# Vision transformer block with patch embedding, masked attention and routed experts

A Trainium2 kernel in raw Bass, and a series of changes to it. Each change is traced through the code, then its result is given.

The kernel embeds the patches of 16 images, runs one masked attention layer over pairs of images, and then a feed-forward layer in which each of 8 experts picks 10 tokens per image. Rows are handled in 6 groups of up to 114. The tensor engine does projections, transposes, gathers, expert layers and scatters into eight PSUM banks. The scalar and vector engines empty those banks into SBUF, while expert weights are loaded into four rotating buffers. Each engine runs its own straight list of calls, and only counting semaphores such as `gather_ps`, `gather_dve`, `k_done` and `ob_done` order the reuse of a bank or buffer across engines.

## The inputs

The reference program's inputs, by name, type and shape:

~~~text
x: float32 [16, 3, 96, 96]
cls_tok: float32 [1, 1, 256]
L0_tok_W_lin: float32 [256, 768]
L0_tok_b_lin: float32 [256]
L0_tok_class_token: float32 [1, 1, 256]
L0_tok_position_embeddings: float32 [1, 37, 256]
L0_attn_Wq: float32 [16, 16]
L0_attn_Wk: float32 [16, 16]
L0_attn_Wv: float32 [16, 16]
L0_attn_Wu: float32 [256, 256]
L0_attn_bu: float32 [256]
L0_ffn_router_w: float32 [8, 256]
L0_ffn_w1: float32 [8, 256, 1024]
L0_ffn_b1: float32 [8, 1024]
L0_ffn_w2: float32 [8, 1024, 256]
L0_ffn_b2: float32 [8, 256]
~~~

## The kernel

This version passes the check below. Parts that the changes do not touch are left out, as marked.

~~~python
from contextlib import ExitStack
import concourse.bass as bass
from concourse import mybir
B, C_IN, IMG, PATCH = 16, 3, 96, 16
D, HEADS, HC = 256, 16, 16
NPATCH = (IMG // PATCH) ** 2
S = NPATCH + 2
TOK = B * S
F = C_IN * PATCH * PATCH
KF = F // 128
E, HID = 8, 1024
NH = HID // 128
CAP = max(1, int(S * 2.0 / E) + 1)
SLOTS = B * CAP
GB = 3
GT = GB * S
G = -(-B // GB)
GTP = G * GT
PAIRS = B // 2
UNITS = G // 2
QW = 64
POS = 18
TRIPLES = POS // 3
VC = HC + 1
NBUF = 4
MASKED = -1e30
WARM, WARM_UP = 512, 2
SETS = ((0, G // 2), (G // 2, G))
SET_ROWS = [(min(b * GB, B) - a * GB) * E for a, b in SETS]
SLOTS_A = SETS[0][1] * GB * CAP
C_ID, C_KM, C_M3, C_PAT, C_ZM, C_D38, C_LM, C_E8, C_I64 = 0, 128, 132, 148, 178, 181, 219, 231, 239
C_CM = C_I64 + 64
C_END = C_CM + 8 * S
def rows(g):
    return min(GT, TOK - g * GT)
def pics(g):
    return min(GB, B - g * GB)
def unit_rows(u):
    return min(2 * GT, TOK - 2 * GT * u)
def pair_needs(g):
    return min(PAIRS, (GB * (g + 1) + 1) // 2)
def tower(nc, xp, wl, rows_a, rows_b, bd, wu, bu, rw, w1, b1, w2, b2, consts, out):
    fp32, bf16 = mybir.dt.float32, mybir.dt.bfloat16
    ALU, ACT, AX = mybir.AluOpType, mybir.ActivationFunctionType, mybir.AxisListType
    with ExitStack() as ctx:
        def sb(name, shape, dt=fp32):
            return ctx.enter_context(nc.sbuf_tensor(name, shape, dt))
        def sem(name):
            return ctx.enter_context(nc.semaphore(name))
        const = sb("const", [128, C_END])
        ident = const[:, C_ID:C_ID + 128]
        constb = sb("constb", [128, C_END - C_E8], bf16)
        e8b = constb[:, 0:8]
# ... lines 54 to 62 left out
        rws = sb("rws", [128, 2, E])
        b1s = sb("b1s", [128, E * NH])
        b2s = sb("b2s", [128, E * 2])
        w1s = sb("w1s", [128, NBUF, 2, HID])
        w2s = sb("w2s", [128, NBUF, NH, D])
        h = sb("h", [128, G, D])
        hb = sb("hb", [128, G, D])
# ... lines 70 to 109 left out
        selg = shared[:, G * E * GB * CAP:2 * G * E * GB * CAP].rearrange("p (g s) -> p g s", g=G)
        tokT = sb("tokT", [128, 2, E, SLOTS])
        gT = km[:].rearrange("p c m t -> p (c m t)")[:, 0:2 * NH * SLOTS].rearrange("p (b k s) -> p b k s", b=2, k=NH)
        yeT = xps[:, 0:2 * E * SLOTS].rearrange("p (c q s) -> p c q s", c=2, q=2)
# ... lines 114 to 116 left out
        bank = [ctx.enter_context(nc.psum_tensor(f"bank{i}", [128, 512], fp32)) for i in range(8)]
        S_BANK, V_BANK, P_BANK, Y_BANK = (0, 1), 2, (3, 4), 5
        WARM_BANK = 0
        PATCH_BANK = (6, 7, 6, 7, 6, 7)
        T_BANK = ((2, 3, 4, 5, 6, 7), (7, 7, 7, 1, 6, 7))
        Q_BANK, K_BANK = (0, 6, 6), (1, 7, 7)
        O_BANK = (6, 6, 6, 6, 6, 7)
        LOGIT_BANK, LOGIT_COL = (7, 5), 256
        ROUTE_BANK = 2
        GATHER_BANK = (0, 1, 3, 6, 2, 5)
        F1_BANK, F2_BANK = (0, 1, 3, 4), (2, 5)
        GATE_BANK = (7, 6, 7)
        YQ_BANK = ((5, 6) * (G // 2), (0, 1, 3, 4, 6, 7))
        SC_BANK = ((2, 7) * (G // 2), (2, 5, 0, 1, 2, 5))
# ... lines 131 to 146 left out
        (h_done, stats_done, mv_done, ve_done, nt_done, rstd_done, xn_done, km_done, vb_done, mx_done, sub_done,
         rs_done, y_done, soft_done, lsh_done, sc_done, z_done, topk_done, lall_done, sel_done, sgt_done, ye_done,
         ob_done, gather_dve, yq_dve) = (
            sem(n) for n in ("h_done", "stats_done", "mv_done", "ve_done", "nt_done", "rstd_done", "xn_done",
                             "km_done", "vb_done", "mx_done", "sub_done", "rs_done", "y_done", "soft_done",
                             "lsh_done", "sc_done", "z_done", "topk_done", "lall_done", "sel_done", "sgt_done",
                             "ye_done", "ob_done", "gather_dve", "yq_dve"))
        (ln_done, r0_done, xnt_done, q_done, k_done, exp_done, pt_done, yt_done, lex_done, gather_act,
         gelu_done, yq_act) = (
            sem(n) for n in ("ln_done", "r0_done", "xnt_done", "q_done", "k_done", "exp_done", "pt_done", "yt_done",
                             "lex_done", "gather_act", "gelu_done", "yq_act"))
        stored = sem("stored")
        def f1_count(e):
            return 3 * NH - 1 if e == 0 else NH * (e + 2)
        block = ctx.enter_context(nc.Block())
        @block.sync
        def _(sp):
# ... lines 164 to 169 left out
            sp.dma_start(rws[:], rw).then_inc(in_rw, 16)
            sp.dma_start(b1s[:], b1).then_inc(in_b, 16)
            sp.dma_start(b2s[:], b2).then_inc(in_b, 16)
            for e in range(E):
                if e >= NBUF:
                    sp.wait_ge(f1_ps, f1_count(e - NBUF))
                sp.dma_start(w1s[:, e % NBUF, :, :], w1[e, :, :, :]).then_inc(in_w1[e % NBUF], 16)
                if e >= NBUF:
                    sp.wait_ge(f2_ps, 2 * (e - NBUF + 1))
                sp.dma_start(w2s[:, e % NBUF, :, :], w2[e, :, :, :]).then_inc(in_w2[e % NBUF], 16)
            for g in range(G):
                sp.wait_ge(ob_done, G + g + 1)
                sp.dma_start(out[g * GT:g * GT + rows(g), :], ob[0:rows(g), g, :]).then_inc(stored, 16)
            sp.wait_ge(stored, 16 * G)
# ... lines 184 to 210 left out
        def _(act):
            act.dma_start(xps[:, 0:KF * rows(0)], xp[:, 0:KF * rows(0)]).then_inc(in_xp[0], 16)
            act.dma_start(add_a[:], rows_a).then_inc(in_rows, 16)
            act.dma_start(add_b[:], rows_b).then_inc(in_rows, 16)
            act.dma_start(const[:], consts).then_inc(in_const, 16)
            act.dma_start(bds[:], bd).then_inc(in_bd, 16)
            act.dma_start(bus[:], bu).then_inc(in_bu, 16)
            nc.scalar.preload_act_table_set("natural_log_exp_and_others")
            def first_rstd(g, norm):
                n = rows(g)
                act.wait_ge(ve_done, norm * G + g + 1)
                nc.scalar.activation(lnv[0:n, g:g + 1], ve[0:n, g:g + 1], ACT.Ln).then_inc(ln_done, 1)
                act.wait_ge(ln_done, norm * G + g + 1)
                nc.scalar.activation(r0[0:n, g:g + 1], lnv[0:n, g:g + 1], ACT.Exp, scale=-0.5).then_inc(r0_done, 1)
            def take_xnT(g, norm):
                n, m = rows(g), pics(g)
                act.wait_ge(xnt_ps, norm * G + g + 1)
                src = bank[T_BANK[norm][g]][:, 0:2 * n].rearrange("p (c t) -> p c t", c=2)
                if norm == 0:
                    for c in range(2):
                        nc.scalar.activation(
                            xn3[:, c, g * GB:g * GB + m, :].rearrange("p b (r t) -> p b r t", r=3),
                            src[:, c, :].rearrange("p (b t) -> p b t", t=S).unsqueeze(2).to_broadcast([128, m, 3, S]),
                            ACT.Copy)
                nc.scalar.activation(xnT[:, :, g * GT:g * GT + n], src, ACT.Copy).then_inc(xnt_done, 1)
            def take_qk(u):
                n = unit_rows(u)
                b0 = 2 * GB * u
                if u == 0:
                    act.wait_ge(qpad_ready, 1)
                act.wait_ge(q_ps, u + 1)
                nc.scalar.activation(qT[:, :, b0:b0 + n // S, 0:S],
                                     bank[Q_BANK[u]][:, 0:2 * n].rearrange("p (c b t) -> p c b t", c=2, t=S),
                                     ACT.Copy, scale=0.25).then_inc(q_done, 1)
                act.wait_ge(k_ps, u + 1)
                if u >= 2:
                    act.wait_ge(km_done, 4 * (u - 1))
                nc.scalar.activation(kf[:, u % 2, :, 0:n],
                                     bank[K_BANK[u]][:, 0:2 * n].rearrange("p (c t) -> p c t", c=2),
                                     ACT.Copy).then_inc(k_done, 1)
            def take_pT(p):
                act.wait_ge(pt_ps, p + 1)
                if p >= 2:
                    act.wait_ge(pv_ps, p - 1)
                nc.scalar.activation(pT[0:GT, p % 2, 0:4, :],
                                     bank[P_BANK[0]][0:GT, :].rearrange("p (t n) -> p t n", t=4),
                                     ACT.Copy).then_inc(pt_done, 1)
                nc.scalar.activation(pT[0:GT, p % 2, 4:6, :],
                                     bank[P_BANK[1]][0:GT, 0:256].rearrange("p (t n) -> p t n", t=2),
                                     ACT.Copy).then_inc(pt_done, 1)
            def take_yT(p):
                act.wait_ge(yt_ps, p + 1)
                nc.scalar.activation(
                    yT[:, :, 2 * p * S:2 * (p + 1) * S].rearrange("p c (b t) -> p c b t", b=2),
                    bank[Y_BANK][:, 0:256].rearrange("p (c b t) -> p c b t", c=2, b=2)[:, :, :, 0:S],
                    ACT.Copy).then_inc(yt_done, 1)
            def weights(p):
                act.wait_ge(sub_done, p + 1)
                nc.scalar.activation(pr[:, p % 2, 0:HEADS, :], pr[:, p % 2, 0:HEADS, :], ACT.Exp).then_inc(exp_done, 1)
            def router_exp(k):
                a, b = SETS[k]
                act.wait_ge(lsh_done, k + 1)
                nc.scalar.activation(lex[0:GT, a:b, :], lsh[0:GT, a:b, :], ACT.Exp).then_inc(lex_done, 1)
            def take_tokens(g):
                act.wait_ge(gather_ps, g + 1)
                n = pics(g) * CAP
                nc.scalar.activation(tokT[:, :, :, g * GB * CAP:g * GB * CAP + n],
                                     bank[GATHER_BANK[g]][:, 0:2 * E * n].rearrange("p (c e s) -> p c e s", c=2, e=E),
                                     ACT.Copy).then_inc(gather_act, 1)
            first_rstd(0, 0)
            first_rstd(1, 0)
            first_rstd(2, 0)
            take_xnT(0, 0)
            take_xnT(1, 0)
            first_rstd(3, 0)
            take_qk(0)
            first_rstd(4, 0)
            take_xnT(2, 0)
            take_xnT(3, 0)
            first_rstd(5, 0)
            weights(0)
            take_qk(1)
            take_pT(0)
            weights(1)
            take_xnT(4, 0)
            take_yT(0)
            take_pT(1)
            take_xnT(5, 0)
            weights(2)
            take_qk(2)
            take_yT(1)
            take_pT(2)
            for p in range(3, 7):
                if p >= 4:
                    first_rstd(p - 4, 1)
                weights(p)
                take_yT(p - 1)
                if p >= 4:
                    take_xnT(p - 4, 1)
                take_pT(p)
            weights(7)
            router_exp(0)
            take_pT(7)
            take_yT(6)
            first_rstd(3, 1)
            take_yT(7)
            take_xnT(3, 1)
            first_rstd(4, 1)
            first_rstd(5, 1)
# ... lines 320 to 323 left out
            router_exp(1)
            act.wait_ge(in_b, 32)
            def gelu(e, c, a, b):
                i = chunks[0]
                chunks[0] += 1
                act.wait_ge(f1_ps, i + 1)
                nc.scalar.activation(gT[:, e % 2, c, a:b], bank[F1_BANK[i % 4]][:, 0:b - a], ACT.Gelu,
                                     bias=b1s[:, e * NH + c:e * NH + c + 1]).then_inc(gelu_done, 1)
            chunks = [0]
            for c in range(NH):
                gelu(0, c, 0, SLOTS_A)
            take_tokens(4)
            for c in range(NH):
                gelu(0, c, SLOTS_A, SLOTS)
                gelu(1, c, 0, SLOTS)
            for e in range(2, E):
                act.wait_ge(f2_ps, 2 * (e - 1))
                for c in range(NH):
                    gelu(e, c, 0, SLOTS)
            for g in range(G):
                act.wait_ge(yq_ps, G + g + 1)
                act.wait_ge(sc_ps, g + 1)
                n = 4 * pics(g) * CAP
                nc.scalar.activation(yq[0:n, g, :], bank[YQ_BANK[1][g]][0:n, 0:D], ACT.Copy).then_inc(yq_act, 1)
        @block.vector
        def _(dve):
            def add_rows(g, norm):
                n = rows(g)
                if norm == 0:
                    dve.wait_ge(patch_done, g + 1)
                    dve.wait_ge(rows_ready, 1)
# ... lines 355 to 361 left out
            def row_stats(g, norm):
                n = rows(g)
                dve.wait_ge(h_done, norm * G + g + 1)
                nc.vector.bn_stats(stat[0:n, g, :], h[0:n, g, :]).then_inc(stats_done, 1)
            def mean_var(g, norm):
                n = rows(g)
                dve.wait_ge(stats_done, norm * G + g + 1)
                nc.vector.bn_aggr(mv[0:n, g, :], stat[0:n, g, :]).then_inc(mv_done, 1)
            def var_eps(g, norm):
                n = rows(g)
                dve.wait_ge(mv_done, norm * G + g + 1)
                nc.vector.tensor_scalar(ve[0:n, g:g + 1], mv[0:n, g, 1:2], 1e-5, None, ALU.add).then_inc(ve_done, 1)
            def newton_square(g, norm):
                n = rows(g)
                dve.wait_ge(r0_done, norm * G + g + 1)
                nc.vector.scalar_tensor_tensor(nt[0:n, g, 0:1], r0[0:n, g:g + 1], ve[0:n, g:g + 1], r0[0:n, g:g + 1],
                                               ALU.mult, ALU.mult).then_inc(nt_done, 1)
            def newton_factor(g, norm):
                n = rows(g)
                dve.wait_ge(nt_done, 2 * (norm * G + g) + 1)
                nc.vector.tensor_scalar(nt[0:n, g, 1:2], nt[0:n, g, 0:1], -0.5, 1.5, ALU.mult, ALU.add).then_inc(nt_done, 1)
            def newton_apply(g, norm):
                n = rows(g)
                dve.wait_ge(nt_done, 2 * (norm * G + g) + 2)
                nc.vector.tensor_tensor(rstd[0:n, g:g + 1], r0[0:n, g:g + 1], nt[0:n, g, 1:2], ALU.mult).then_inc(rstd_done, 1)
# ... lines 387 to 397 left out
            def norm_stats(g, norm):
                add_rows(g, norm)
                row_stats(g, norm)
                mean_var(g, norm)
                var_eps(g, norm)
            def norm_apply(g, norm):
                newton_square(g, norm)
                newton_factor(g, norm)
                newton_apply(g, norm)
                normalise(g, norm)
            def spread_k(u):
                n = unit_rows(u)
                t0 = 2 * GT * u
                dve.wait_ge(k_done, u + 1)
                for m in range(4):
                    nc.vector.tensor_scalar(km[:, :, m, t0:t0 + n], kf[:, u % 2, :, 0:n],
                                            const[:, C_KM + m:C_KM + m + 1], None, ALU.mult).then_inc(km_done, 1)
            def subtract_max(p):
                dve.wait_ge(s_ps, p + 1)
                for f in range(2):
                    nc.vector.tensor_reduce(mx[:, p % 2, 8 * f:8 * f + 8],
                                            bank[S_BANK[f]][:, 0:8 * S].rearrange("p (h t) -> p h t", h=8), AX.X,
                                            ALU.max).then_inc(mx_done, 1)
                if p >= 2:
                    dve.wait_ge(pt_ps, p - 1)
                for f in range(2):
                    dve.wait_ge(mx_done, 2 * p + f + 1)
                    last = nc.vector.tensor_tensor(
                        pr[:, p % 2, 8 * f:8 * f + 8, :],
                        bank[S_BANK[f]][:, 0:8 * S].rearrange("p (h t) -> p h t", h=8),
                        mx[:, p % 2, 8 * f:8 * f + 8].unsqueeze(2).to_broadcast([128, 8, S]), ALU.subtract)
                last.then_inc(sub_done, 1)
            def take_v(p):
                dve.wait_ge(v_ps, p + 1)
                if p >= 2:
                    dve.wait_ge(pv_ps, p - 1)
                nc.vector.tensor_tensor(
                    vb[0:GT, p % 2, :, :, 0:HC], bank[V_BANK][0:GT, :].rearrange("p (b h c) -> p b h c", b=2, h=HEADS),
                    const[0:GT, C_M3:C_M3 + HEADS].unsqueeze(1).unsqueeze(3).to_broadcast([GT, 2, HEADS, HC]),
                    ALU.mult).then_inc(vb_done, 1)
            def weight_sums(p):
                dve.wait_ge(pv_ps, p + 1)
                nc.vector.reciprocal(rs[:, p % 2, :], pair_y()[:, :, HC]).then_inc(rs_done, 1)
# ... lines 441 to 447 left out
            def pair_y():
                return bank[Y_BANK][:, 0:HEADS * VC].rearrange("p (h c) -> p h c", h=HEADS)
            def divide(p):
                weight_sums(p)
                divide_y(p)
            def set_logits(k):
                w = SETS[k][1] - SETS[k][0]
                return bank[LOGIT_BANK[k]][0:GT, LOGIT_COL:LOGIT_COL + w * E].rearrange("p (g e) -> p g e", e=E)
            def router_max(k):
                a, b = SETS[k]
                dve.wait_ge(logit_ps, b)
                nc.vector.tensor_reduce(rmax[0:GT, a:b], set_logits(k), AX.X, ALU.max).then_inc(soft_done, 1)
# ... lines 460 to 465 left out
            def router_sum(k):
                a, b = SETS[k]
                dve.wait_ge(lex_done, k + 1)
                nc.vector.tensor_reduce(rsum[0:GT, a:b], lex[0:GT, a:b, :], AX.X, ALU.add).then_inc(soft_done, 1)
            def router_reciprocal(k):
                a, b = SETS[k]
                dve.wait_ge(soft_done, 3 * k + 2)
                nc.vector.reciprocal(rrec[0:GT, a:b], rsum[0:GT, a:b]).then_inc(soft_done, 1)
# ... lines 474 to 491 left out
            TOPK_STEPS = 10
            def best_eight(k):
                r = slice(0, SET_ROWS[k])
                dve.wait_ge(route_ps, k + 1)
                nc.vector.max(top[r, k, 0, :], bank[ROUTE_BANK][r, 0:S]).then_inc(topk_done, 1)
            def without_best_eight(k):
                r = slice(0, SET_ROWS[k])
                dve.wait_ge(topk_done, TOPK_STEPS * k + 1)
                nc.vector.match_replace(rv2[r, k, :], top[r, k, 0, :], bank[ROUTE_BANK][r, 0:S],
                                        -1.0).then_inc(topk_done, 1)
            def next_eight(k):
                r = slice(0, SET_ROWS[k])
                dve.wait_ge(topk_done, TOPK_STEPS * k + 2)
                nc.vector.max(top[r, k, 1, :], rv2[r, k, :]).then_inc(topk_done, 1)
# ... lines 506 to 529 left out
            def slot_numbers(k):
                r = slice(0, SET_ROWS[k])
                dve.wait_ge(topk_done, TOPK_STEPS * k + 9)
                nc.vector.tensor_tensor(slot[r, k, :], cpick[r, k, :], picked[r, k, :], ALU.mult).then_inc(topk_done, 1)
# ... lines 534 to 548 left out
            def take_tokens(g):
                dve.wait_ge(gather_ps, g + 1)
                n = pics(g) * CAP
                nc.vector.tensor_copy(tokT[:, :, :, g * GB * CAP:g * GB * CAP + n],
                                      bank[GATHER_BANK[g]][:, 0:2 * E * n].rearrange("p (c e s) -> p c e s", c=2, e=E)
                                      ).then_inc(gather_dve, 1)
            def take_gates(r):
                dve.wait_ge(sgt_ps, r + 1)
# ... lines 557 to 560 left out
                last.then_inc(sgt_done, 1)
            nc.vector.memset(shared[:, 0:WARM], 0.0).then_inc(warm_ready, 1)
            norm_stats(0, 0)
            norm_stats(1, 0)
# ... lines 565 to 570 left out
            norm_stats(4, 0)
            spread_k(0)
            take_v(0)
            norm_apply(4, 0)
            norm_stats(5, 0)
            subtract_max(0)
            norm_apply(5, 0)
            take_v(1)
            spread_k(1)
            subtract_max(1)
            divide(0)
            take_v(2)
            subtract_max(2)
            divide(1)
            take_v(3)
            spread_k(2)
            for p in range(3, 7):
                subtract_max(p)
                divide(p - 1)
                if p >= 4:
                    norm_apply(p - 4, 1)
                take_v(p + 1)
                if p < 6:
                    norm_stats(p - 3, 1)
            subtract_max(7)
            router_max(0)
            weight_sums(6)
            router_shift(0)
            divide_y(6)
            router_sum(0)
            add_rows(3, 1)
            router_reciprocal(0)
            row_stats(3, 1)
            router_columns(0)
            mean_var(3, 1)
# ... lines 606 to 665 left out
            def take_ye(e):
                for c in range(2):
                    dve.wait_ge(f2_ps, 2 * e + c + 1)
                    bias = b2s[:, 2 * e + c:2 * e + c + 1]
                    full, m, w = (G - 1) * GB * CAP, GB * CAP, pics(G - 1) * CAP
                    nc.vector.tensor_scalar(
                        yeT[:, c, e // 4, 0:4 * full].rearrange("p (g e s) -> p g e s", g=G - 1, e=4)[:, :, e % 4, :],
                        bank[F2_BANK[c]][:, 0:full].rearrange("p (g s) -> p g s", s=m), bias, None, ALU.add)
                    nc.vector.tensor_scalar(yeT[:, c, e // 4, 4 * full + e % 4 * w:4 * full + (e % 4 + 1) * w],
                                            bank[F2_BANK[c]][:, full:SLOTS], bias, None, ALU.add).then_inc(ye_done, 1)
            def add_out(q, g):
                n = rows(g)
                dve.wait_ge(sc_ps, q * G + g + 1)
                if q == 1:
                    dve.wait_ge(ob_done, g + 1)
                nc.vector.tensor_tensor(ob[0:n, g, :], bank[SC_BANK[q][g]][0:n, 0:D],
                                        (h if q == 0 else ob)[0:n, g, :], ALU.add).then_inc(ob_done, 1)
            dve.wait_ge(in_b, 32)
            for e in range(E):
                if e == 4:
                    for g in range(G + 2):
                        if g < G:
                            dve.wait_ge(yq_ps, g + 1)
                            n = 4 * pics(g) * CAP
                            nc.vector.tensor_copy(yq[0:n, g, :], bank[YQ_BANK[0][g]][0:n, 0:D]).then_inc(yq_dve, 1)
                        if g >= 2:
                            add_out(0, g - 2)
                take_ye(e)
            for g in range(G):
                add_out(1, g)
        @block.tensor
        def _(pe):
            def mm(out_, lhsT, rhs, start=True, stop=True, **kw):
                return nc.tensor.matmul(out_, lhsT, rhs, start=start, stop=stop, **kw)
            def warm_up():
                pe.wait_ge(warm_ready, 1)
                for _ in range(WARM_UP):
                    mm(bank[WARM_BANK][:, 0:WARM], shared[:, 0:128], shared[:, 0:WARM])
            def keep_warm(n, free):
                for _ in range(n):
                    mm(bank[free][:, 0:128], ident, ident)
            def patches(g):
                n = rows(g)
                pe.wait_ge(in_xp[g], 16)
                if g >= 2:
                    pe.wait_ge(h_done, g - 1)
                x = xps[:, KF * GT * g:KF * GT * g + KF * n].rearrange("p (k t) -> p k t", k=KF)
                for k in range(KF):
                    if g == 0 and k % 2 == 0:
                        pe.wait_ge(in_wl[k // 2], 16)
                    last = mm(bank[PATCH_BANK[g]][0:n, 0:D], x[:, k, :], wls[:, k, :], k == 0, k == KF - 1)
                last.then_inc(patch_done, 1)
            def transpose_rows(g, norm):
                n = rows(g)
                pe.wait_ge(xn_done, norm * G + g + 1)
                if norm == 0:
                    if g == 0:
                        pe.wait_ge(in_const, 16)
                    if g == 4:
                        pe.wait_ge(q_done, 2)
                    if g == 5:
                        pe.wait_ge(k_done, 2)
                elif g == 0:
                    pe.wait_ge(k_done, UNITS)
                elif g < 3:
                    pe.wait_ge(xnt_done, G + g)
                elif g == 3:
                    pe.wait_ge(sub_done, PAIRS)
                else:
                    pe.wait_ge(h_done, G + g + 1)
                for c in range(2):
                    last = mm(bank[T_BANK[norm][g]][:, c * n:c * n + n], xn[0:n, g, c * 128:c * 128 + 128],
                              ident[0:n, 0:n], is_transpose=True)
                last.then_inc(xnt_ps, 1)
            def project(u, which, dst, done):
                n = unit_rows(u)
                t0 = 2 * GT * u
                pe.wait_ge(xnt_done, 2 * u + 2)
                if u == 1:
                    pe.wait_ge(h_done, 5 + which)
                if u == 0:
                    pe.wait_ge(in_bd, 16)
                for c in range(2):
                    last = mm(bank[dst][:, c * n:c * n + n], bds[:, which, :], xnT[:, c, t0:t0 + n])
                last.then_inc(done, 1)
            def project_q(u):
                project(u, 0, Q_BANK[u], q_ps)
            def project_k(u):
                project(u, 1, K_BANK[u], k_ps)
            def values(p):
                pe.wait_ge(xnt_done, min(G, (2 * p + 1) // GB + 1))
                if p >= 1:
                    pe.wait_ge(vb_done, p)
                for b in range(2):
                    dst = bank[V_BANK][0:GT, b * D:b * D + D].rearrange("p (f c r) -> p c f r", f=2, c=2)
                    for c in range(2):
                        last = mm(dst[:, c, :, :], xn3[:, c, 2 * p + b, :], bds[:, 2, :])
                last.then_inc(v_ps, 1)
            def scores(p):
# ... lines 765 to 771 left out
                for f in range(2):
                    for b in range(2):
                        mm(bank[S_BANK[f]][64 * b:64 * b + 64, 0:8 * S], id64b[64 * f:64 * f + S, :],
                           causalb[64 * f:64 * f + S, :], True, False, skip_group_check=True)
                for c in range(2):
                    for f in range(2):
                        for b in range(2):
                            t = (2 * p + b) * S
                            last = mm(bank[S_BANK[f]][64 * b:64 * b + 64, 4 * S * c:4 * S * (c + 1)],
                                      qT[64 * f:64 * f + 64, c, 2 * p + b, :], km[64 * f:64 * f + 64, c, :, t:t + S],
                                      False, c == 1, skip_group_check=True)
                last.then_inc(s_ps, 1)
            def transpose_weights(p):
                pe.wait_ge(exp_done, p + 1)
                if p == 0:
                    pe.wait_ge(empty_heads_ready, 1)
                    pe.wait_ge(xnt_done, 3)
                else:
                    pe.wait_ge(pt_done, 2 * p)
                for t in range(TRIPLES):
                    last = mm(bank[P_BANK[t // 4]][0:GT, 128 * (t % 4):128 * (t % 4) + 128],
                              pr[:, p % 2, 3 * t:3 * t + 3, :], ident, is_transpose=True)
                last.then_inc(pt_ps, 1)
            def weigh_values(p):
                pe.wait_ge(pt_done, 2 * p + 2)
                pe.wait_ge(vb_done, p + 1)
                if p == 0:
                    pe.wait_ge(ones_ready, 1)
                    pe.wait_ge(xnt_done, 4)
                else:
                    pe.wait_ge(yt_done, p)
                for t in range(TRIPLES):
                    m = min(3, HEADS - 3 * t)
                    for b in range(2):
                        last = mm(bank[Y_BANK][64 * b:64 * b + 64, 3 * t * VC:(3 * t + m) * VC],
                                  pT[0:GT, p % 2, t, 64 * b:64 * b + 64], vb[0:GT, p % 2, b, 3 * t:3 * t + m, :])
                last.then_inc(pv_ps, 1)
            def transpose_y(p):
                pe.wait_ge(y_done, p + 1)
                for c in range(2):
                    last = mm(bank[Y_BANK][:, c * 128:c * 128 + 128], ys[:, p % 2, 8 * c:8 * c + 8, :], ident,
                              is_transpose=True)
                last.then_inc(yt_ps, 1)
            def attention_out(g):
                n = rows(g)
                if g == 0:
                    pe.wait_ge(in_wu, 16)
                    pe.wait_ge(q_done, UNITS)
                elif g < 5:
                    pe.wait_ge(h_done, G + g)
                else:
                    pe.wait_ge(lsh_done, 1)
                pe.wait_ge(yt_done, pair_needs(g))
                for c in range(2):
                    last = mm(bank[O_BANK[g]][0:n, 0:D], yT[:, c, g * GT:g * GT + n], wus[:, c, :], c == 0, c == 1)
                last.then_inc(o_ps, 1)
            def route(g):
                k = 0 if g < SETS[0][1] else 1
                pe.wait_ge(xnt_done, G + g + 1)
                if g == 0:
                    pe.wait_ge(in_rw, 16)
                if g == G - 1:
                    pe.wait_ge(xnT_pad_ready, 1)
                c0 = LOGIT_COL + (g - SETS[k][0]) * E
                for c in range(2):
                    last = mm(bank[LOGIT_BANK[k]][0:GT, c0:c0 + E], xnT[:, c, g * GT:g * GT + GT], rws[:, c, :],
                              c == 0, c == 1)
                last.then_inc(logit_ps, 1)
            def spread_router(k):
                a, b = SETS[k]
                pe.wait_ge(z_done, k + 1)
                pe.wait_ge(vb_done, PAIRS)
                if k == 1:
                    pe.wait_ge(sel_done, a)
                for g in range(a, b):
                    last = mm(bank[ROUTE_BANK][0:SET_ROWS[k], 0:S], zr[0:rows(g), g, 0:SET_ROWS[k]],
                              const[0:rows(g), C_D38:C_D38 + S], g == a, g == b - 1)
                last.then_inc(route_ps, 1)
            def slots_back(k):
                a, b = SETS[k]
                pe.wait_ge(lall_done, k + 1)
                for g in range(a, b):
                    m = pics(g)
                    last = mm(bank[ROUTE_BANK][0:rows(g), (g - a) * E:(g - a + 1) * E],
                              lall[0:SET_ROWS[k], GB * g:GB * g + m, :], e8b[0:SET_ROWS[k], :])
                last.then_inc(slot_ps, 1)
            def gather(g):
                n, m = rows(g), pics(g) * CAP
                pe.wait_ge(sel_done, g + 1)
                if g == 1:
                    pe.wait_ge(xnt_done, G + 4)
                if g == 2:
                    pe.wait_ge(pt_done, 2 * PAIRS)
                if g == 3:
                    pe.wait_ge(xnt_done, G + 5)
                if g == 4:
                    pe.wait_ge(sel_done, G)
                if g == 5:
                    pe.wait_ge(lsh_done, 2)
                for c in range(2):
                    last = mm(bank[GATHER_BANK[g]][:, c * E * m:c * E * m + E * m], xn[0:n, g, c * 128:c * 128 + 128],
                              sel[0:n, g, 0:E * m])
                last.then_inc(gather_ps, 1)
            chunks = [0]
            def chunk1(e, c, a, b):
                i = chunks[0]
                chunks[0] += 1
                if i >= 4:
                    pe.wait_ge(gelu_done, i - 3)
                for k in range(2):
                    last = mm(bank[F1_BANK[i % 4]][:, 0:b - a], w1s[:, e % NBUF, k, c * 128:c * 128 + 128],
                              tokT[:, k, e, a:b], k == 0, k == 1)
                last.then_inc(f1_ps, 1)
            def layer2(e):
                pe.wait_ge(in_w2[e % NBUF], 16 * (e // NBUF + 1))
                pe.wait_ge(gelu_done, f1_count(e))
                if e == 4:
                    pe.wait_ge(ob_done, G - 1)
                for c in range(2):
                    if e >= 1:
                        pe.wait_ge(ye_done, 2 * e - 1 + c)
                    for k in range(NH):
                        last = mm(bank[F2_BANK[c]][:, 0:SLOTS], w2s[:, e % NBUF, k, c * 128:c * 128 + 128],
                                  gT[:, e % 2, k, :], k == 0, k == NH - 1)
                    last.then_inc(f2_ps, 1)
            def transpose_gates(r):
                if r == 0:
                    pe.wait_ge(h_done, 2 * G)
                    pe.wait_ge(xnt_done, 2 * G)
                if r == 1:
                    pe.wait_ge(gather_dve, 2)
                if r == 2:
                    pe.wait_ge(sgt_done, 1)
                for k in range(4):
                    q, g = k // 2, 2 * r + k % 2
                    n, m = rows(g), pics(g) * CAP
                    pe.wait_ge(selg_done, g + 1)
                    last = mm(bank[GATE_BANK[r]][0:4 * m, k * GT:k * GT + n], selg[0:n, g, 4 * q * m:4 * (q + 1) * m],
                              ident[0:n, 0:n], is_transpose=True)
                last.then_inc(sgt_ps, 1)
            def transpose_ye(q, g, c):
                m = pics(g) * CAP
                return mm(bank[YQ_BANK[q][g]][0:4 * m, c * 128:c * 128 + 128],
                          yeT[:, c, q, 4 * g * GB * CAP:4 * g * GB * CAP + 4 * m], ident, is_transpose=True)
            def scatter(q, g):
                n, m = rows(g), 4 * pics(g) * CAP
                mm(bank[SC_BANK[q][g]][0:n, 0:D], sgT[0:m, q, g, 0:n], yq[0:m, g, :]).then_inc(sc_ps, 1)
            warm_up()
            patches(0)
            patches(1)
            patches(2)
            transpose_rows(0, 0)
            patches(3)
            transpose_rows(1, 0)
            patches(4)
            project_q(0)
            project_k(0)
            transpose_rows(2, 0)
            transpose_rows(3, 0)
            values(0)
            patches(5)
            scores(0)
            values(1)
            project_q(1)
            project_k(1)
            transpose_weights(0)
            scores(1)
            weigh_values(0)
            values(2)
            transpose_rows(4, 0)
            transpose_y(0)
            transpose_weights(1)
            transpose_rows(5, 0)
            scores(2)
            weigh_values(1)
            values(3)
            project_q(2)
            project_k(2)
            transpose_y(1)
            transpose_weights(2)
            for p in range(3, 7):
                scores(p)
                weigh_values(p - 1)
                if p >= 5:
                    route(p - 5)
                values(p + 1)
                transpose_y(p - 1)
                transpose_weights(p)
                if p >= 4:
                    transpose_rows(p - 4, 1)
                if p < 6:
                    attention_out(p - 3)
            scores(7)
            route(2)
            weigh_values(6)
            attention_out(3)
            transpose_weights(7)
            transpose_y(6)
            keep_warm(2, S_BANK[0])
            spread_router(0)
            weigh_values(7)
            keep_warm(4, P_BANK[1])
            transpose_y(7)
            keep_warm(2, P_BANK[1])
            attention_out(4)
            slots_back(0)
            attention_out(5)
            transpose_rows(3, 1)
            gather(0)
            route(3)
            gather(1)
            keep_warm(2, P_BANK[1])
            transpose_rows(4, 1)
            gather(2)
            transpose_rows(5, 1)
            route(4)
            route(5)
            pe.wait_ge(in_w1[0], 16)
            pe.wait_ge(gather_act, 2)
            pe.wait_ge(gather_dve, 1)
            for c in range(4):
                chunk1(0, c, 0, SLOTS_A)
            spread_router(1)
            for c in range(4, NH):
                chunk1(0, c, 0, SLOTS_A)
            slots_back(1)
            transpose_gates(0)
            gather(3)
            gather(4)
            gather(5)
            transpose_gates(1)
            transpose_gates(2)
            pe.wait_ge(in_w1[1], 16)
            pe.wait_ge(gather_act, 3)
            pe.wait_ge(gather_dve, 3)
            for c in range(NH):
                chunk1(0, c, SLOTS_A, SLOTS)
                chunk1(1, c, 0, SLOTS)
            for e in range(E):
                if 1 <= e < E - 1:
                    pe.wait_ge(in_w1[(e + 1) % NBUF], 16 * ((e + 1) // NBUF + 1))
                    for c in range(NH):
                        chunk1(e + 1, c, 0, SLOTS)
                        if e == 4 and c == 0:
                            pe.wait_ge(sgt_done, 3)
                            pe.wait_ge(ye_done, 8)
                        if e == 4 and 2 <= c < G + 2:
                            pe.wait_ge(yq_dve, c - 1)
                            if c >= 4:
                                pe.wait_ge(ob_done, c - 3)
                            scatter(0, c - 2)
                        if e == 4 and c < G:
                            if c >= 2:
                                pe.wait_ge(yq_dve, c - 1)
                            transpose_ye(0, c, 0)
                            transpose_ye(0, c, 1).then_inc(yq_ps, 1)
                layer2(e)
            pe.wait_ge(gelu_done, f1_count(E - 1))
            pe.wait_ge(ob_done, G)
            pe.wait_ge(ye_done, 2 * E - 1)
            for g in range(G):
                transpose_ye(1, g, 0)
            pe.wait_ge(ye_done, 2 * E)
            for g in range(G):
                transpose_ye(1, g, 1).then_inc(yq_ps, 1)
            for g in range(G):
                pe.wait_ge(yq_act, max(g + 1, 3 if g >= 2 else 0))
                if g >= 4:
                    pe.wait_ge(ob_done, G + g - 3)
                scatter(1, g)
def shape_constants():
    import numpy as np
    c = np.zeros((128, C_END), np.float32)
    p = np.arange(128)
# ... lines 1046 to 1068 left out
def kernel(x, cls_tok, L0_tok_W_lin, L0_tok_b_lin, L0_tok_class_token, L0_tok_position_embeddings, L0_attn_Wq,
           L0_attn_Wk, L0_attn_Wv, L0_attn_Wu, L0_attn_bu, L0_ffn_router_w, L0_ffn_w1, L0_ffn_b1, L0_ffn_w2,
           L0_ffn_b2):
    import numpy as np
    import concourse.bacc as bacc
    from concourse.bass_utils import run_bass_kernel_spmd
    a = lambda v: np.ascontiguousarray(np.asarray(v))
# ... lines 1076 to 1093 left out
    w1 = a(L0_ffn_w1).reshape(E, 2, 128, HID).transpose(0, 2, 1, 3)
    b1 = a(L0_ffn_b1).reshape(E * NH, 128).T
    w2 = a(L0_ffn_w2).reshape(E, NH, 128, D).transpose(0, 2, 1, 3)
    b2 = a(L0_ffn_b2).reshape(E * 2, 128).T
    arrays = dict(xp=xp, wl=wl, rows_a=rows_a, rows_b=rows_b, bd=bd, wu=wu, bu=bu, rw=rw, w1=w1, b1=b1, w2=w2, b2=b2,
# ... lines 1099 to 1101 left out
    args = [nc.dram_tensor(n, v.shape, mybir.dt.float32, kind="ExternalInput").ap() for n, v in arrays.items()]
    out = nc.dram_tensor("out_dram", (TOK, D), mybir.dt.float32, kind="ExternalOutput").ap()
# ... lines 1104 to 1107 left out
~~~

## The check

Each version is built for the chip and then run in the instruction-level simulator with its race detector on. The run must end, and the outputs must be finite and agree with the reference within bounds. A version can fail by a data race (a PSUM bank conflict among them), a semaphore race, a deadlock, NaN or inf, wrong values, a read of memory that it has not written, or a refusal by the build. The simulator fills memory that was never written with NaN and refuses most reads of bytes that still belong to an earlier tile.

## Change 1, to the kernel above

~~~diff
--- before.py
+++ after.py
@@ -701,9 +701,9 @@
                 pe.wait_ge(warm_ready, 1)
                 for _ in range(WARM_UP):
                     mm(bank[WARM_BANK][:, 0:WARM], shared[:, 0:128], shared[:, 0:WARM])
-            def keep_warm(n, free):
+            def keep_warm(n):
                 for _ in range(n):
-                    mm(bank[free][:, 0:128], ident, ident)
+                    mm(bank[WARM_BANK][:, 0:128], ident, ident)
             def patches(g):
                 n = rows(g)
                 pe.wait_ge(in_xp[g], 16)
@@ -967,12 +967,12 @@
             attention_out(3)
             transpose_weights(7)
             transpose_y(6)
-            keep_warm(2, S_BANK[0])
+            keep_warm(2)
             spread_router(0)
             weigh_values(7)
-            keep_warm(4, P_BANK[1])
+            keep_warm(4)
             transpose_y(7)
-            keep_warm(2, P_BANK[1])
+            keep_warm(2)
             attention_out(4)
             slots_back(0)
             attention_out(5)
@@ -980,7 +980,7 @@
             gather(0)
             route(3)
             gather(1)
-            keep_warm(2, P_BANK[1])
+            keep_warm(2)
             transpose_rows(4, 1)
             gather(2)
             transpose_rows(5, 1)
~~~

The change drops the bank argument of `keep_warm` and sends all of its matmuls to columns 0:128 of `bank[WARM_BANK]`, which is bank 0. Two things are to be checked: whether `subtract_max(7)` has finished reading `S_BANK[0]` before the first of these matmuls, and whether bank 0 holds no result of `gather(0)` still to be read by `take_tokens(0)` when the `keep_warm(2)` after `gather(1)` runs.

`S_BANK[0]` is bank 0, so the first `keep_warm(2)` writes where it wrote before. Ahead of it, `transpose_weights(7)` waits for `exp_done` 8. `weights(7)` waits for `sub_done` 8, which `subtract_max(7)` raises on its last subtraction, queued behind the bank 0 half in the strict FIFO of the vector engine. Bank 0 is free there, and no later call up to `gather(0)` puts a live result in it.

`GATHER_BANK[0]` is 0 as well. `gather(0)` fills columns 0:480 (2 × 8 × 30), and `take_tokens(0)` reads all 480 after waiting only for `gather_ps` 1. Between `gather(0)` and the `keep_warm(2)` behind `gather(1)`, the tensor engine waits for `xnt_done` 10 and `sel_done` 2. The first counts `take_xnT(3, 1)`, the second a selection; neither counts a take. The first wait on takes is `pe.wait_ge(gather_act, 2)`, after `route(5)`.

The filler matmuls therefore write columns 0:128 of bank 0 with nothing ordering them against the read by `take_tokens(0)`. Two engines use one bank unordered, and gathered tokens can be overwritten by an identity product.

Verdict: it fails with a data race.

Result: the version failed with a data race.

~~~text
PsumBankConflict: PSUM bank conflict (core 0): Activation READ(bank0) and the earlier PE WRITE(bank0) both use PSUM bank 0, partitions 0-31, and nothing orders them: the earlier instruction is PE instruction #398 and engine Activation is only synchronized with PE instructions through #392. Two engines may not access one 2048-byte PSUM bank within the same 32-partition quadrant at the same time, reads included and whether or not their bytes overlap (here partitions 0-127 on PE and 0-127 on Activation): the bank is one single-ported RAM per partition and the hardware does not arbitrate. On trn2 the NEFF runs to completion and NRT reports TRAINIUM_NC_ERROR_TYPE_PSUM_COLLISION (NRT_EXEC_COMPLETED_WITH_ERR, code 1004), a colliding read can return corrupted data and a colliding Activation or DVE write is mostly dropped; measured for every pairing of a PE write, an Activation read or write and a DVE read or write in one block, clean across quadrants and across banks. Order the two with a semaphore wait, or put them on different banks. (neuron-cc's scheduler fences such pairs, in a pass concourse does not run; Tile serializes the accesses to each PSUM bank.)
[cut]
~~~

## Change 2, to the kernel above

~~~diff
--- before.py
+++ after.py
@@ -24,7 +24,7 @@
 VC = HC + 1
 NBUF = 4
 MASKED = -1e30
-WARM, WARM_UP = 512, 2
+WARM, WARM_UP = 256, 3
 SETS = ((0, G // 2), (G // 2, G))
 SET_ROWS = [(min(b * GB, B) - a * GB) * E for a, b in SETS]
 SLOTS_A = SETS[0][1] * GB * CAP
@@ -233,7 +233,7 @@
                             src[:, c, :].rearrange("p (b t) -> p b t", t=S).unsqueeze(2).to_broadcast([128, m, 3, S]),
                             ACT.Copy)
                 nc.scalar.activation(xnT[:, :, g * GT:g * GT + n], src, ACT.Copy).then_inc(xnt_done, 1)
-            def take_qk(u):
+            def take_q(u):
                 n = unit_rows(u)
                 b0 = 2 * GB * u
                 if u == 0:
@@ -242,6 +242,8 @@
                 nc.scalar.activation(qT[:, :, b0:b0 + n // S, 0:S],
                                      bank[Q_BANK[u]][:, 0:2 * n].rearrange("p (c b t) -> p c b t", c=2, t=S),
                                      ACT.Copy, scale=0.25).then_inc(q_done, 1)
+            def take_k(u):
+                n = unit_rows(u)
                 act.wait_ge(k_ps, u + 1)
                 if u >= 2:
                     act.wait_ge(km_done, 4 * (u - 1))
@@ -283,13 +285,15 @@
             take_xnT(0, 0)
             take_xnT(1, 0)
             first_rstd(3, 0)
-            take_qk(0)
+            take_q(0)
+            take_k(0)
             first_rstd(4, 0)
             take_xnT(2, 0)
             take_xnT(3, 0)
             first_rstd(5, 0)
             weights(0)
-            take_qk(1)
+            take_q(1)
+            take_k(1)
             take_pT(0)
             weights(1)
             take_xnT(4, 0)
@@ -297,13 +301,15 @@
             take_pT(1)
             take_xnT(5, 0)
             weights(2)
-            take_qk(2)
+            take_q(2)
             take_yT(1)
             take_pT(2)
             for p in range(3, 7):
                 if p >= 4:
                     first_rstd(p - 4, 1)
                 weights(p)
+                if p == 3:
+                    take_k(2)
                 take_yT(p - 1)
                 if p >= 4:
                     take_xnT(p - 4, 1)
@@ -336,10 +342,13 @@
             for c in range(NH):
                 gelu(0, c, SLOTS_A, SLOTS)
                 gelu(1, c, 0, SLOTS)
-            for e in range(2, E):
-                act.wait_ge(f2_ps, 2 * (e - 1))
-                for c in range(NH):
-                    gelu(e, c, 0, SLOTS)
+            with act.Fori(1, E // 2) as pair:
+                for e in range(2):
+                    act.wait_ge(f2_ps, 4 * pair + (2 * e - 2))
+                    for c in range(NH):
+                        act.wait_ge(f1_ps, 2 * NH * pair + (NH * (e + 1) + c + 1))
+                        nc.scalar.activation(gT[:, e, c, :], bank[F1_BANK[c % 4]][:, 0:SLOTS], ACT.Gelu,
+                                             bias=b1s[:, bass.ds(2 * NH * pair + (NH * e + c), 1)]).then_inc(gelu_done, 1)
             for g in range(G):
                 act.wait_ge(yq_ps, G + g + 1)
                 act.wait_ge(sc_ps, g + 1)
@@ -583,13 +592,14 @@
             subtract_max(2)
             divide(1)
             take_v(3)
-            spread_k(2)
             for p in range(3, 7):
                 subtract_max(p)
                 divide(p - 1)
                 if p >= 4:
                     norm_apply(p - 4, 1)
                 take_v(p + 1)
+                if p == 3:
+                    spread_k(2)
                 if p < 6:
                     norm_stats(p - 3, 1)
             subtract_max(7)
@@ -923,10 +933,10 @@
             transpose_rows(0, 0)
             patches(3)
             transpose_rows(1, 0)
+            transpose_rows(2, 0)
             patches(4)
             project_q(0)
             project_k(0)
-            transpose_rows(2, 0)
             transpose_rows(3, 0)
             values(0)
             patches(5)
~~~

The change resizes the warm-up, splits `take_qk`, delays `take_k(2)` and `spread_k(2)`, moves `transpose_rows(2, 0)` ahead of `patches(4)`, and rolls the later Gelu calls into a `Fori` loop. Two things are to be checked: whether the loop's `f1_ps` and `f2_ps` counts, banks and `b1s` offsets equal the unrolled ones, and whether bank 7 keeps `project_k(2)`'s result until the later `take_k(2)`.

`act.Fori(1, E // 2)` runs `pair` = 1, 2, 3, and the inner `e` makes the expert `2 * pair + e`, so 2 to 7. The unrolled wait `2 * (e - 1)` becomes 4·pair + 2e − 2, as written. Before expert 2 there are 8 + 16 = 24 chunks, so chunk c of an expert x has index 8(x + 1) + c. Its `f1_ps` target is one more: 16·pair + 8(e + 1) + c + 1, the printed sum. That index modulo 4 is c modulo 4, so the bank agrees. The bias column 8x + c is 16·pair + 8e + c, and `gT[:, e, c, :]` is the parity slot. Increments total 24 + 48 = 72, which is `f1_count(7)`.

`K_BANK[2]` is 7, and `project_k(2)` writes columns 0:304 of it. The calls that follow use banks 5, 3 and 4, 0 and 1, 2, and 6 for `attention_out(0)`. The next writer of bank 7 is `transpose_rows(0, 1)`, which first passes `pe.wait_ge(k_done, UNITS)`, 3. Only `take_k(2)` makes the third count. It waits for `k_ps` 3, which `project_k(2)` raises ahead of `scores(3)`, so the result is intact when it is read. `take_k(2)` stands behind `weights(3)`, which needs `scores(3)`, and `spread_k(2)` behind `take_v(4)`, which needs `values(4)`; the tensor engine issues both ahead of that wait, so the delay closes no circle. The moved `transpose_rows(2, 0)` writes bank 4, unused until then, and waits for `xn_done` 3, which needs no result of `patches(4)`.

Verdict: it passes the check.

Result: the version passed the check.

## Change 3, to the kernel above

~~~diff
--- before.py
+++ after.py
@@ -885,8 +885,6 @@
             def layer2(e):
                 pe.wait_ge(in_w2[e % NBUF], 16 * (e // NBUF + 1))
                 pe.wait_ge(gelu_done, f1_count(e))
-                if e == 4:
-                    pe.wait_ge(ob_done, G - 1)
                 for c in range(2):
                     if e >= 1:
                         pe.wait_ge(ye_done, 2 * e - 1 + c)
@@ -898,8 +896,6 @@
                 if r == 0:
                     pe.wait_ge(h_done, 2 * G)
                     pe.wait_ge(xnt_done, 2 * G)
-                if r == 1:
-                    pe.wait_ge(gather_dve, 2)
                 if r == 2:
                     pe.wait_ge(sgt_done, 1)
                 for k in range(4):
@@ -916,7 +912,6 @@
             def scatter(q, g):
                 n, m = rows(g), 4 * pics(g) * CAP
                 mm(bank[SC_BANK[q][g]][0:n, 0:D], sgT[0:m, q, g, 0:n], yq[0:m, g, :]).then_inc(sc_ps, 1)
-            warm_up()
             patches(0)
             patches(1)
             patches(2)
~~~

The change removes the `ob_done` wait in `layer2(4)`, the `gather_dve` wait in `transpose_gates(1)`, and the call of `warm_up`. Two things are to be checked: whether `add_out(0, 4)` has finished reading bank 2 before `layer2(4)` writes `F2_BANK[0]`, and whether `take_tokens(3)` has finished reading bank 6 before `transpose_gates(1)` writes it.

`SC_BANK[0][4]` and `F2_BANK[0]` are both bank 2. In the expert 4 step the last wait on the vector engine's sums is at c = 7, for `ob_done` 4, which `add_out(0, 3)` raises. `layer2(4)` then waits for `gelu_done` 48 and `ye_done` 7, and `take_ye(3)` has already made the latter. Nothing counts `add_out(0, 4)`, so its read of bank 2 is unordered against `layer2(4)`. That is a fault, but it lies deep in the expert loop.

`GATHER_BANK[3]` and `GATE_BANK[1]` are both bank 6. `gather(3)` writes columns 0:480, and the vector engine's `take_tokens(3)` reads them after `gather_ps` 4. `transpose_gates(1)` writes columns 0:456 on 120 partitions. Between the two, the tensor engine waits on `sel_done`, `lsh_done` and `selg_done` 3 and 4, which count no take. The next wait on `gather_dve` stands behind `transpose_gates(2)`.

The transposes thus write bank 6 with no order against the copy out of it. The Trainium skill, page "PSUM — Partial Sum Buffer", says two engines on one bank and quadrant collide without arbitration. This call precedes the expert loop, so it is met first.

Verdict: it fails with a data race.

Result: the version failed with a data race.

~~~text
PsumBankConflict: PSUM bank conflict (core 0): DVE READ(bank6) and the earlier PE WRITE(bank6) both use PSUM bank 6, partitions 0-31, and nothing orders them: the earlier instruction is PE instruction #442 and engine DVE is only synchronized with PE instructions through #434. Two engines may not access one 2048-byte PSUM bank within the same 32-partition quadrant at the same time, reads included and whether or not their bytes overlap (here partitions 0-119 on PE and 0-127 on DVE): the bank is one single-ported RAM per partition and the hardware does not arbitrate. On trn2 the NEFF runs to completion and NRT reports TRAINIUM_NC_ERROR_TYPE_PSUM_COLLISION (NRT_EXEC_COMPLETED_WITH_ERR, code 1004), a colliding read can return corrupted data and a colliding Activation or DVE write is mostly dropped; measured for every pairing of a PE write, an Activation read or write and a DVE read or write in one block, clean across quadrants and across banks. Order the two with a semaphore wait, or put them on different banks. (neuron-cc's scheduler fences such pairs, in a pass concourse does not run; Tile serializes the accesses to each PSUM bank.)
[cut]
~~~

## Change 4, to the kernel above

~~~diff
--- before.py
+++ after.py
@@ -701,9 +701,6 @@
                 pe.wait_ge(warm_ready, 1)
                 for _ in range(WARM_UP):
                     mm(bank[WARM_BANK][:, 0:WARM], shared[:, 0:128], shared[:, 0:WARM])
-            def keep_warm(n, free):
-                for _ in range(n):
-                    mm(bank[free][:, 0:128], ident, ident)
             def patches(g):
                 n = rows(g)
                 pe.wait_ge(in_xp[g], 16)
@@ -967,12 +964,9 @@
             attention_out(3)
             transpose_weights(7)
             transpose_y(6)
-            keep_warm(2, S_BANK[0])
             spread_router(0)
             weigh_values(7)
-            keep_warm(4, P_BANK[1])
             transpose_y(7)
-            keep_warm(2, P_BANK[1])
             attention_out(4)
             slots_back(0)
             attention_out(5)
@@ -980,7 +974,6 @@
             gather(0)
             route(3)
             gather(1)
-            keep_warm(2, P_BANK[1])
             transpose_rows(4, 1)
             gather(2)
             transpose_rows(5, 1)
@@ -996,18 +989,18 @@
                 chunk1(0, c, 0, SLOTS_A)
             slots_back(1)
             transpose_gates(0)
-            gather(3)
             gather(4)
             gather(5)
             transpose_gates(1)
-            transpose_gates(2)
             pe.wait_ge(in_w1[1], 16)
-            pe.wait_ge(gather_act, 3)
-            pe.wait_ge(gather_dve, 3)
+            pe.wait_ge(gather_act, 4)
+            pe.wait_ge(gather_dve, 2)
             for c in range(NH):
                 chunk1(0, c, SLOTS_A, SLOTS)
                 chunk1(1, c, 0, SLOTS)
             for e in range(E):
+                if e == 1:
+                    transpose_gates(2)
                 if 1 <= e < E - 1:
                     pe.wait_ge(in_w1[(e + 1) % NBUF], 16 * ((e + 1) // NBUF + 1))
                     for c in range(NH):
@@ -1015,14 +1008,14 @@
                         if e == 4 and c == 0:
                             pe.wait_ge(sgt_done, 3)
                             pe.wait_ge(ye_done, 8)
-                        if e == 4 and 2 <= c < G + 2:
-                            pe.wait_ge(yq_dve, c - 1)
-                            if c >= 4:
-                                pe.wait_ge(ob_done, c - 3)
-                            scatter(0, c - 2)
+                        if e == 4 and 1 <= c <= G:
+                            pe.wait_ge(yq_dve, c)
+                            if c >= 2:
+                                pe.wait_ge(ob_done, c - 1)
+                            scatter(0, c - 1)
                         if e == 4 and c < G:
-                            if c >= 2:
-                                pe.wait_ge(yq_dve, c - 1)
+                            if c >= 1:
+                                pe.wait_ge(yq_dve, c)
                             transpose_ye(0, c, 0)
                             transpose_ye(0, c, 1).then_inc(yq_ps, 1)
                 layer2(e)
~~~

The change removes `keep_warm` and the `gather(3)` call, alters the `gather_act` and `gather_dve` targets, delays `transpose_gates(2)`, and issues each `scatter(0, …)` one step earlier. Two things are to be checked: whether the remaining gathers and takes bring `gather_ps` and `gather_act` to every awaited value, and whether `ob_done` can reach `c - 1` before `transpose_ye(0, c, …)` is issued.

`gather_ps` rises once per `gather` call, and calls 0, 1, 2, 4 and 5 remain, so it ends at 5 and a `take_tokens(5)` waiting for 6 never starts. The targets `gather_act` 4 and `gather_dve` 2 need six takes, so they cannot both be met.

Before that, `gather(4)`, now the fourth call, lifts `gather_ps` to 4 and releases `take_tokens(3)`. It reads columns 0:480 of `bank[GATHER_BANK[3]]`, bank 6. Earlier writers there are narrower: `patches` and `attention_out` 256 columns, `transpose_rows` 228, `project_q(1)` 2 × 228 = 456, `project_q(2)` 304. `transpose_gates(1)` also ends at 456. Columns 456:480 have never been written, and the take reads them; below them lie stale rows.

At e = 4 and c = 2 the tensor engine waits for `ob_done` 1 before `transpose_ye(0, 2, …)`. `add_out(0, 0)` raises it in the vector pass g = 2, behind `yq_ps` 3, while `yq_ps` stands at 2 until that transpose. This circle is a second fault, but the gathers stand before the expert loop, so the unwritten part of bank 6 is read first.

Verdict: it reads memory that it has not written, or goes out of bounds.

Result: the version read memory that it had not written, or went out of bounds.

~~~text
RuntimeError: Attempt to read data for psum tensor bank6 (id: 7) accessed memory that's partially uninitialized
~~~

## Change 5, to the kernel above

This one passes the check and is taken as given; later changes start from it.

~~~diff
--- before.py
+++ after.py
@@ -701,9 +701,6 @@
                 pe.wait_ge(warm_ready, 1)
                 for _ in range(WARM_UP):
                     mm(bank[WARM_BANK][:, 0:WARM], shared[:, 0:128], shared[:, 0:WARM])
-            def keep_warm(n, free):
-                for _ in range(n):
-                    mm(bank[free][:, 0:128], ident, ident)
             def patches(g):
                 n = rows(g)
                 pe.wait_ge(in_xp[g], 16)
@@ -967,12 +964,9 @@
             attention_out(3)
             transpose_weights(7)
             transpose_y(6)
-            keep_warm(2, S_BANK[0])
             spread_router(0)
             weigh_values(7)
-            keep_warm(4, P_BANK[1])
             transpose_y(7)
-            keep_warm(2, P_BANK[1])
             attention_out(4)
             slots_back(0)
             attention_out(5)
@@ -980,7 +974,6 @@
             gather(0)
             route(3)
             gather(1)
-            keep_warm(2, P_BANK[1])
             transpose_rows(4, 1)
             gather(2)
             transpose_rows(5, 1)
~~~

## Change 6, on top of change 5

~~~diff
--- before.py
+++ after.py
@@ -882,8 +882,6 @@
             def layer2(e):
                 pe.wait_ge(in_w2[e % NBUF], 16 * (e // NBUF + 1))
                 pe.wait_ge(gelu_done, f1_count(e))
-                if e == 4:
-                    pe.wait_ge(ob_done, G - 1)
                 for c in range(2):
                     if e >= 1:
                         pe.wait_ge(ye_done, 2 * e - 1 + c)
@@ -895,8 +893,6 @@
                 if r == 0:
                     pe.wait_ge(h_done, 2 * G)
                     pe.wait_ge(xnt_done, 2 * G)
-                if r == 1:
-                    pe.wait_ge(gather_dve, 2)
                 if r == 2:
                     pe.wait_ge(sgt_done, 1)
                 for k in range(4):
@@ -913,7 +909,6 @@
             def scatter(q, g):
                 n, m = rows(g), 4 * pics(g) * CAP
                 mm(bank[SC_BANK[q][g]][0:n, 0:D], sgT[0:m, q, g, 0:n], yq[0:m, g, :]).then_inc(sc_ps, 1)
-            warm_up()
             patches(0)
             patches(1)
             patches(2)
~~~

The change deletes the `warm_up` call, the `gather_dve` wait ahead of `transpose_gates(1)`, and the `ob_done` wait ahead of `layer2(4)`. Two things are to be checked: whether the remaining waits keep `transpose_gates(1)` from writing bank 6 until `take_tokens(3)` has read it, and whether they keep `layer2(4)` from writing bank 2 until `add_out(0, 4)` has read `scatter(0, 4)`'s result.

`gather(3)` writes bank 6, columns 0:480 on 128 partitions, and raises `gather_ps` to 4. The vector engine's `take_tokens(3)` waits for that count and copies all 480 columns into `tokT`. The tensor engine goes on with `gather(4)` into bank 2, `gather(5)` into bank 5, and `transpose_gates(1)`. `GATE_BANK[1]` is 6, and its four transposes fill columns 0:456 of partitions 0:120. Its remaining wait is `pe.wait_ge(selg_done, g + 1)`, for 3 and 4, and the two gathers ahead wait on `sel_done` and `lsh_done`. None of these counts a take; the next `gather_dve` wait, for 3, comes after `transpose_gates(2)`. The transposes and the copy share bank 6 with no order between them, and gathered tokens can be replaced by gates.

In bank 2, `scatter(0, 4)` leaves columns 0:256 for `add_out(0, 4)`, the fifth `ob_done`. The largest `ob_done` awaited in the expert 4 step is 4, and `layer2(4)` adds only `in_w2[0]` 32, `gelu_done` 48 and `ye_done` 7 before it writes bank 2, so it overwrites columns 0:160 unordered. That second fault lies in the expert loop, behind `transpose_gates(1)`, so bank 6 is met first.

Verdict: it fails with a data race.

Result: the version failed with a data race.

~~~text
PsumBankConflict: PSUM bank conflict (core 0): DVE READ(bank6) and the earlier PE WRITE(bank6) both use PSUM bank 6, partitions 0-31, and nothing orders them: the earlier instruction is PE instruction #432 and engine DVE is only synchronized with PE instructions through #424. Two engines may not access one 2048-byte PSUM bank within the same 32-partition quadrant at the same time, reads included and whether or not their bytes overlap (here partitions 0-119 on PE and 0-127 on DVE): the bank is one single-ported RAM per partition and the hardware does not arbitrate. On trn2 the NEFF runs to completion and NRT reports TRAINIUM_NC_ERROR_TYPE_PSUM_COLLISION (NRT_EXEC_COMPLETED_WITH_ERR, code 1004), a colliding read can return corrupted data and a colliding Activation or DVE write is mostly dropped; measured for every pairing of a PE write, an Activation read or write and a DVE read or write in one block, clean across quadrants and across banks. Order the two with a semaphore wait, or put them on different banks. (neuron-cc's scheduler fences such pairs, in a pass concourse does not run; Tile serializes the accesses to each PSUM bank.)
[cut]
~~~
